# A change to a kernel

A Trainium2 kernel in Tile. Each change is traced through the code before it is run; then its result is given, and at the end why.

## The inputs

From the reference program:

~~~python
kernel_name = 'mk_recurrent_d1_jaxref_r4_2a51d3'
~~~

The reference program's inputs, by name, type and shape:

~~~text
L0_attn_x: float32 [8, 512, 512]
L0_attn_Wq: float32 [512, 256]
L0_attn_Wk: float32 [512, 256]
L0_attn_Wkg1: float32 [512, 16]
L0_attn_Wkg2: float32 [16, 256]
L0_attn_bkg2: float32 [256]
L0_attn_Wv: float32 [512, 512]
L0_attn_Wg: float32 [512, 512]
L0_attn_bg: float32 [512]
L0_attn_Wo: float32 [512, 512]
L0_attn_ln1_w: float32 [512]
L0_attn_ln2_w: float32 [512]
L0_attn_W1: float32 [512, 1408]
L0_attn_W3: float32 [512, 1408]
L0_attn_W2: float32 [1408, 512]
L0_ffn_U: float32 [8, 512, 64]
L0_ffn_V: float32 [8, 64, 512]
L0_ffn_W1: float32 [512, 512]
L0_ffn_b1: float32 [512]
L0_ffn_W2: float32 [512, 8]
L0_ffn_b2: float32 [8]
~~~

## The kernel

This version passes the check below. Parts that the changes do not touch are left out, as marked.

~~~python
import math
from contextlib import ExitStack
import numpy as np
import concourse.bass as bass
import concourse.tile as tile
from concourse import mybir
from concourse.bass import ds
from concourse._compat import with_exitstack
F32 = mybir.dt.float32
F32R = mybir.dt.float32r
BF16 = mybir.dt.bfloat16
I32 = mybir.dt.int32
# ... lines 13 to 15 left out
PSUM = bass.MemoryType.PSUM
DRAM = bass.MemoryType.DRAM
P = 128
NB = 8
L = 512
D = 512
NCH = NB * L // P
NBLK = NCH // 2
KC = D // P
DQ = 256
NH = 16
HD = 32
NR = 16
NE = 8
FF = 1408
NF = FF // P
# ... lines 32 to 43 left out
):
# ... lines 45 to 64 left out
    const = ctx.enter_context(tc.tile_pool(name="const", bufs=1))
# ... lines 66 to 69 left out
    mask, ln2 = cb[:, :P], cb[:, P + DQ :]
# ... lines 71 to 78 left out
    flag = const.tile([1, 1], F32, name="flag")
    flag_i = const.tile([1, 1], I32, name="flag_i")
    def run(sch):
        sch.sort(key=lambda e: e[0])
        with tc.manual_schedule():
            for _, fn in sch:
                fn()
    w2ctx = ExitStack()
    w2p = w2ctx.enter_context(tc.tile_pool(name="w2p", bufs=1, side="right", reuse_waits="tile"))
# ... lines 88 to 91 left out
    def load_w2(sch, t, step, pl):
# ... lines 93 to 97 left out
        def dma():
            r["raw"] = pl.tile([P, D], F32, tag="raw", name="raw", bufs=4)
            sync.dma_start(out=r["raw"], in_=src[k * P : (k + 1) * P, :])
        def scale():
            if sc is not None:
                dve.tensor_scalar(r["raw"], r["raw"], sc[:, k : k + 1], None, ALU.mult)
# ... lines 104 to 113 left out
            dve.tensor_tensor(lo, r["raw"], hi.bitcast(F32), ALU.subtract)
        sch.append((t, dma))
        for d, fn in ((13.8, scale), (19.2, mean), (19.5, center), (21.2, lambda: act.copy(hi, r["raw"])), (23.3, split)):
# ... lines 117 to 119 left out
    a2 = p1.enter_context(tc.tile_pool(name="a2", bufs=2))
    psT = p1.enter_context(tc.tile_pool(name="psT", bufs=2, space=PSUM))
    psM = p1.enter_context(tc.tile_pool(name="psM", bufs=4, space=PSUM))
    psS = p1.enter_context(tc.tile_pool(name="psS", bufs=2, space=PSUM))
    T1 = 25.45
    def bank(pl, name):
        return pl.tile([P, 512], F32, tag="b", name=name)
# ... lines 127 to 138 left out
    def weight_ops(sch):
        raws = {}
        def dma(src, w, k, tag):
            def go():
                if tag == "rr":
                    if k % 2 == 0:
                        raws["rr"] = a2.tile([P, 2, 512], F32, tag=tag, name="raw", bufs=1)
                    r = raws["rr"][:, k % 2]
                else:
                    r = a2.tile([P, 512], F32, tag=tag, name="raw", bufs=4 if tag == "raw" else 2)
# ... lines 149 to 153 left out
        def lo(w, k):
            return lambda: dve.tensor_tensor(w[1][:, k], raws[id(w), k], w[0][:, k].bitcast(F32), ALU.subtract)
        def lo_f1(w, k):
            e = pool if k > 1 else dve
            return lambda: e.tensor_tensor(w[1][:, k], raws[id(w), k], w[0][:, k].bitcast(F32), ALU.subtract)
# ... lines 159 to 164 left out
        def qk_lo(w, k):
            def go():
                for q, sc in ((0, ln1), (1, ln1k)):
                    c = slice(q * DQ, (q + 1) * DQ)
                    dve.scalar_tensor_tensor(w[1][:, k, c], raws[id(w), k][:, c], sc[:, k : k + 1],
                                             w[0][:, k, c].bitcast(F32), ALU.mult, ALU.subtract)
            return go
        for src, w, tags, td, th, tl, fh, fl in (
            (F1, F1w, ("raw",) * 4, -29.0, (-14.2, -14.1, -13.0, -12.8), (-13.0, -12.4, -12.9, -12.75), hi, lo_f1),
            (Wqk, QKw, ("va", "va", "rr", "rr"), -28.4, (0.5, 1.9, 3.3, 3.6), (1.1, 2.5, 3.65, 3.8), qk_hi, qk_lo),
            (VT, Vw, ("vh", "vh", "vl", "vl"), -20.0, (5.0, 7.0, 7.1, 7.2), (7.145, 7.146, 7.18, 7.2), hi, lo),
            (Ur, Uw, ("raw",) * 4, -6.0, (T1 + 4.0, T1 + 5.2, T1 + 6.6, T1 + 7.4), (T1 + 4.6, T1 + 5.8, T1 + 7.2, T1 + 8.0), hi, lo),
        ):
            for k in range(KC):
                sch.append((td + 0.1 * k, dma(src, w, k, tags[k])))
                sch.append((th[k], fh(w, k)))
                sch.append((tl[k], fl(w, k)))
# ... lines 182 to 185 left out
        def g1l():
            dve.tensor_tensor(g1st[:, :, :, 1, :], b3(g1raw), g1st[:, :, :, 0, :].bitcast(F32), ALU.subtract)
        def f2s():
            act.copy(f2st[:, :, 0, :], f2raw)
            dve.tensor_tensor(f2st[:, :, 1, :], f2raw, f2st[:, :, 0, :].bitcast(F32), ALU.subtract)
            act.copy(g2st, g2raw[:96])
            dve.tensor_tensor(g2st[64:96], g2raw[64:96], g2st[64:96].bitcast(F32), ALU.subtract)
        sch.append((-29.4, lambda: sync.dma_start(out=ca, in_=pk_a)))
        sch.append((-28.5, lambda: sync.dma_start(out=cc, in_=pk_c)))
        sch.append((-18.0, lambda: sync.dma_start(out=cb, in_=pk_b)))
        sch.append((-7.0, lambda: dve.tensor_scalar(ln1k, ln1, KSCALE, None, ALU.mult)))
        sch.append((-0.9, lambda: act.copy(ones2, ones[:2, :96])))
        sch.append((-14.5, g1s))
        sch.append((-13.1, g1l))
        sch.append((-1.0, f2s))
    def ffn_block(sch, b, B):
# ... lines 202 to 204 left out
        def at(o, fn, o_end=None, o_beg=None, o_b1=None):
            if end and o_end is not None:
                o = o_end
            if b == 0 and o_beg is not None:
                o = o_beg
            if b == 1 and o_b1 is not None:
                o = o_b1 - T1
            sch.append((base + o, fn))
        r2b = r2_all[:, 2 * b : 2 * b + 2]
        def x_load():
            c["x"] = []
            for j in range(2):
# ... lines 217 to 219 left out
                c["x"].append(xt)
        def x_stats(js):
# ... lines 222 to 230 left out
            dve.tensor_scalar(c["ve"][:, s], c["mv"][:, s, 1], EPS, None, ALU.add)
# ... lines 232 to 234 left out
        def x_norm(js):
            for j in js:
                dve.tensor_scalar(c["x"][j], c["x"][j], c["mv"][:, j, 0:1], c["rs"][:, j : j + 1],
                                  ALU.subtract, ALU.mult)
        def x_ve():
# ... lines 240 to 242 left out
            dve.tensor_scalar(t, t, EPS, None, ALU.add)
# ... lines 244 to 248 left out
        def r2_lo():
            dve.tensor_tensor(c["r2s"][:, :, 1], r2b, c["r2s"][:, :, 0].bitcast(F32), ALU.subtract)
# ... lines 251 to 282 left out
        def trans(key, src, j):
            def go():
                pt = c[key, j] = bank(psT, "p" + key)
                s = c[src][j]
                for k in range(KC):
                    nc.tensor.transpose(pt[:, k * P : (k + 1) * P], s[:, k * P : (k + 1) * P], ident)
            return go
# ... lines 290 to 296 left out
        def x_lo(j):
            def go():
                s = slice(j * P, (j + 1) * P)
                dve.tensor_tensor(c["xl"][:, :, s], c["xT", j].rearrange("p (k t) -> p k t", k=KC),
                                  c["xh"][:, :, s].bitcast(F32), ALU.subtract)
            return go
        for j in range(2):
            at(-T1 + 15.95 + 0.44 * j, trans("xT", "x", j), None, -13.25 + 0.1 * j, 11.3 + 0.01 * j)
# ... lines 305 to 319 left out
        def z1l():
            dve.tensor_tensor(c["zs"][32:64], c["zf"][32:64], c["zs"][32:64].bitcast(F32), ALU.subtract)
# ... lines 322 to 325 left out
        for e in range(KC):
            def h_mm(e=e):
# ... lines 328 to 330 left out
                if e % 2 == 0:
                    c["ph"] = bank(psM, "ph")
# ... lines 333 to 336 left out
            def h_relu(e=e):
                c["hr", e] = a2.tile([P, 2 * P], F32, tag="hr", name="hr")
                act.activation(c["hr", e], c["ph", e], AF.Relu, bias=b1c[:, e : e + 1], scale=1.0)
            def h_hi(e=e):
                act.copy(c["hh"][:, e], c["hr", e])
            def h_lo(e=e):
                dve.tensor_tensor(c["hl"][:, e], c["hr", e], c["hh"][:, e].bitcast(F32), ALU.subtract)
# ... lines 344 to 352 left out
        def z_min():
            c["z"] = a2.tile([P, 2, 2, P], F32, name="z", bufs=1)
            for y in range(2):
                dve.tensor_scalar(c["z"][:, y].rearrange("p j t -> p (j t)"), c["pz"][:, y * 2 * P : (y + 1) * 2 * P],
                                  bkc[:, y : y + 1], 0.0, ALU.add, ALU.min)
        def z_abs():
            c["zt"] = a2.tile([P, 4, P], F32, tag="zt", name="zt", bufs=1)
            for y in range(2):
                act.activation(c["zt"][:, 2 * y : 2 * y + 2].rearrange("p j t -> p (j t)"),
                               c["pz"][:, y * 2 * P : (y + 1) * 2 * P], AF.Abs, bias=bkc[:, y : y + 1], scale=1.0)
        def z_exp():
            act.activation(c["zt"], c["zt"], AF.Exp, scale=-1.0)
        def z_g():
            z = c["z"] = c["z"].rearrange("p y j t -> p (y j) t")
            dve.tensor_tensor(z, z, c["zt"], ALU.subtract)
        def z_tot():
            z = c["z"]
            t = a2.tile([P, 4], F32, name="ztot", bufs=1)
            dve.tensor_reduce(t, z, AX.X, ALU.add)
            dve.scalar_tensor_tensor(z[:, :, 0], t, -0.5, z[:, :, 0], ALU.mult, ALU.add)
        def z_cum():
            c["cu"] = a2.tile([P, 4, P], F32, tag="zt", name="cu", bufs=1)
            for m in range(4):
                dve.tensor_tensor_scan(c["cu"][:, m], ones, c["z"][:, m], 0.0, ALU.mult, ALU.add)
# ... lines 377 to 384 left out
        def lg_mm():
            pl = c["pl"] = bank(psS, "pl")
            for k in range(KC):
                w = f2st[:, k].rearrange("p a e -> p (a e)")
                mm(pl[:16, : 2 * P], w, c["hh"][:, k], start=(k == 0), stop=False)
                mm(pl[:16, : 2 * P], w, c["hl"][:, k], start=False, stop=(k == KC - 1))
        def lg_copy():
            c["lg"] = a2.tile([16, 2 * P], F32, name="lg", bufs=1)
            act.copy(c["lg"], c["pl"][:16, : 2 * P])
# ... lines 394 to 400 left out
        def lg_max():
            l2 = c["l2"]
            al = c["al"] = a2.tile([P, 2, NE], F32, name="al")
            dve.tensor_tensor(al, l2[:, :, 0, :], l2[:, :, 1, :], ALU.add)
            dve.tensor_tensor(al, al, b2c[:, None, :].to_broadcast([P, 2, NE]), ALU.add)
            m = c["m"] = a2.tile([P, 2], F32, name="smx")
            dve.tensor_reduce(m, al, AX.X, ALU.max)
            dve.tensor_tensor(al, al, m[:, :, None].to_broadcast([P, 2, NE]), ALU.subtract)
        def lg_sum():
            al, m = c["al"], c["m"]
            dve.tensor_reduce(m, al, AX.X, ALU.add)
# ... lines 412 to 420 left out
        def qk_mm(a):
            ps = c["pqk", a] = bank(psM, "pqk")
# ... lines 423 to 427 left out
        def e_exp():
            for nm, sc in (("ep", 1.0 / 16.0), ("em", -1.0 / 16.0)):
                c[nm] = a2.tile([P, 2, 2, P], F32, name=nm, bufs=1)
                act.activation(c[nm].rearrange("p y j t -> p (y j) t"), c["cu"], AF.Exp, scale=sc)
# ... lines 432 to 442 left out
        def sp_1():
            c["rr"] = a2.tile([P, 2, 512], F32, tag="rr", name="rr", bufs=1)
            dve.tensor_tensor(c["rr"], qkv(), c["sp"][:, :, 0], ALU.subtract)
            dve.tensor_copy(c["sp"][:, :, 1], c["rr"])
        def sp_2():
            pool.tensor_tensor(c["sp"][:, :, 2], c["rr"], c["sp"][:, :, 1], ALU.subtract)
# ... lines 449 to 479 left out
        for j in range(2):
            def vx_mm(j=j):
                ps = c["pvx", j] = bank(psM, "pvx")
# ... lines 483 to 494 left out
            def v_lo(j=j):
                c["vl", j] = a2.tile([P, KC, P], F32R, tag="vl", name="vl")
                dve.tensor_tensor(c["vl", j], c["vT", j].rearrange("p (k t) -> p k t", k=KC),
                                  c["vh", j].bitcast(F32), ALU.subtract)
            def f_mm(j=j):
                ps = c["pf", j] = bank(psM, "pf")
# ... lines 501 to 511 left out
            at(T1 + 6.1 + 0.44 * j, trans("vT", "va", j), 21.2 + 0.01 * j)
# ... lines 513 to 518 left out
    sch, B = [], {}
# ... lines 520 to 524 left out
    def steepness():
# ... lines 526 to 529 left out
        dve.tensor_reduce(flag, pt[:1, :P], AX.X, ALU.min)
        dve.tensor_scalar(flag, flag, DECAY_MIN, None, ALU.is_lt)
        dve.tensor_tensor(ee_all, e_all[:, : NCH - 1], e_all[:, 1:], ALU.mult)
    sch.append(((NBLK - 1) * T1 + 27.0, steepness))
    def warm_up():
        z = a2.tile([P, 2 * P], F32, tag="hr", name="warm")
        dve.memset(z, 0.0)
        zb = z.bitcast(BF16)
        ps = bank(psM, "warm")
        for _ in range(12):
            mm(ps, zb[:, :P], zb, start=True, stop=True)
    sch.append((-30.0, warm_up))
    run(sch)
    p1.close()
    p3x = ExitStack()
    p3a = p3x.enter_context(tc.tile_pool(name="p3a", bufs=1, reuse_waits="tile"))
    p2 = ExitStack()
# ... lines 547 to 554 stand in the diff
    T2 = 12.8
    X = NCH * T2
    def gla_chunk(sch, i, C):
        c = C[i] = {}
        first = i % 4 == 0
        last = i % 4 == 3
        r2 = r2_all[:, i : i + 1]
        r2sq = r2sq_all[:, i : i + 1]
        base = i * T2
        v3 = lambda t: t.rearrange("p (h e) -> p h e", e=HD)
        def at(o, fn, o_end=None, o_pre=None):
            if i == NCH - 1 and o_end is not None:
                o = o_end
            if i == NCH - 2 and o_pre is not None:
# ... lines 569 to 575 stand in the diff
            c["qs"] = a2.tile([96, NE, 2, P], BF16, tag="qs", name="qs", bufs=2)
            v = sp_d[i // 2][i % 2].rearrange("s a (c h) y t -> s a c (h y t)", c=NR)
            for dst, a, slots in ((c["ks"], 1, KSLOT), (c["qs"], 0, QSLOT)):
                n = 0
                for s0, step, cnt in slots:
                    src = v[s0 : s0 + cnt, a] if step else v[s0 : s0 + 1, a].to_broadcast([cnt, NR, 2 * NE * P])
                    sync.dma_start(out=dst[n * NR : (n + cnt) * NR].rearrange("p h y t -> p (h y t)"), in_=src)
                    n += cnt
        def load_k():
            if not last:
                c["kt"] = a2.tile([P, DQ], F32, tag="kt", name="kt", bufs=2)
                sync.dma_start(out=c["kt"], in_=kt_d[i // 2][i % 2])
            if not first:
                c["qc"] = a2.tile([P, 2, P], F32, tag="qc", name="qc", bufs=2)
                sync.dma_start(out=c["qc"], in_=qc_d[i // 2][i % 2])
        at(-T2 + (-5.0 if i == 1 else 3.0), load_x)
        at(-T2 + 4.5, load_s)
        at(-T2 + 6.5, load_k)
        def trans(src):
            def go():
                c["pt"] = psT.tile([P, 512], F32, tag="b", name="pt")
                for k in range(KC):
                    nc.tensor.transpose(c["pt"][:, k * P : (k + 1) * P], c[src][:, k * P : (k + 1) * P], ident)
            return go
        def thi(key, bufs):
            def go():
                c[key + "h"] = a2.tile([P, KC, P], F32R, tag=key + "h", name=key + "h", bufs=bufs)
                act.copy(c[key + "h"], c["pt"].rearrange("p (k t) -> p k t", k=KC))
            return go
        def tlo(key, bufs):
            def go():
                c[key + "l"] = a2.tile([P, KC, P], F32R, tag=key + "l", name=key + "l", bufs=bufs)
                dve.tensor_tensor(c[key + "l"], c["pt"].rearrange("p (k t) -> p k t", k=KC),
                                  c[key + "h"].bitcast(F32), ALU.subtract)
            return go
        def proj(key, x, w):
            def go():
                ps = c[key] = psM.tile([P, 512], F32, tag="b", name=key)
# ... lines 614 to 616 left out
        at((6.3, 2.65, 4.85, 6.52, 6.55, 9.1)[min(i, 5)] - T2, trans("xn"))
        at((6.9, 3.22, 4.9, 6.53, 8.1, 9.6)[min(i, 5)] - T2, thi("x", 2))
        at((7.5, 3.23, 5.95, 6.9, 8.56, 10.6)[min(i, 5)] - T2, tlo("x", 2))
        at(0.0, proj("pv", "x", w2t["v"]))
        def v_a():
            c["v"] = a2.tile([P, D], F32, tag="v", name="v")
            act.activation(c["v"], c["pv"], AF.Copy, scale=r2sq)
        def v_b():
            c["vs"] = a2.tile([P, 3, D], BF16, tag="vs", name="vs", bufs=2)
            act.activation(c["vs"][:, 0], c["pv"], AF.Copy, scale=r2sq)
        def v_c():
            c["rv"] = a2.tile([P, D], F32, tag="rv", name="rv")
            dve.tensor_tensor(c["rv"], c["v"], c["vs"][:, 0], ALU.subtract)
# ... lines 630 to 633 left out
        at((4.0, 10.0, 8.1, 8.1, 10.15)[min(i, 4)], lambda: pool.tensor_tensor(c["vs"][:, 2], c["rv"], c["vs"][:, 1], ALU.subtract), 10.0)
        for y in range(2):
            def sc(y=y):
                ps = c["psc", y] = psC.tile([P, NE, P], F32, tag="b", name="psc")
# ... lines 638 to 643 left out
                c["at", y] = a2.tile([P, 3, NE, P], BF16, tag="at", name="at", bufs=3)
                act.copy(c["at", y][:, 0], c["am", y])
            def rr(y=y):
                (pool if i > 1 or (i, y) == (1, 0) else dve).tensor_tensor(c["am", y], c["am", y], c["at", y][:, 0], ALU.subtract)
            def a1(y=y):
                act.copy(c["at", y][:, 1], c["am", y])
            def a3(y=y):
                dve.tensor_tensor(c["at", y][:, 2], c["am", y], c["at", y][:, 1], ALU.subtract)
# ... lines 652 to 658 left out
        def g_a():
            c["gt"] = a2.tile([P, D], F32, tag="gt", name="gt", bufs=2)
            dve.scalar_tensor_tensor(c["gt"], c["pg"], r2, bgc, ALU.mult, ALU.add)
        at((8.53, 11.0, 6.95, 8.53)[min(i, 3)], g_a)
        at(11.9 if i else T2 + 7.15, lambda: act.activation(c["gt"], c["gt"], AF.Silu))
        if not last:
            def kvm():
                c["pk"] = psK.tile([P, 2, DQ], F32, tag="b", name="pk")
# ... lines 667 to 671 left out
            def kvs():
                if not first:
                    dve.tensor_tensor(c["kv"], c["kv"], C[i - 1]["Sn"], ALU.add)
            def kvn():
                c["Sn"] = a2.tile([P, 2, DQ], F32, tag="S", name="S", bufs=2)
                for y in range(2):
                    act.activation(c["Sn"][:, y], c["kv"][:, y], AF.Copy, scale=ee_all[:, i, y : y + 1])
            at(9.55, kvm)
            at(T2 + 0.9, kve)
            at(T2 + 1.5, kvs)
            at(T2 + (2.1, 6.06, 5.6, 2.1)[min(i, 3)], kvn)
        def inter():
            if not first:
                for y in range(2):
                    mm(c["po"][:, y, :, 0], c["qc"][:, y], C[i - 1]["Sn"][:, y].rearrange("p (h e) -> p h e", e=HD),
                       start=False, stop=True, skip_group_check=True)
        def av(y):
            def go():
                if y == 0:
                    c["po"] = psO.tile([P, 2, NE, 2, HD], F32, tag="b", name="po")
                a, vs = c["at", y], c["vs"]
                for hh in range(NE):
                    h = y * NE + hh
                    cs = slice(h * HD, (h + 1) * HD)
                    o = c["po"][:, y, hh]
# ... lines 697 to 699 left out
                for hh in range(NE):
                    cs = slice((y * NE + hh) * HD, (y * NE + hh + 1) * HD)
                    mm(c["po"][:, y, hh, 0], a[:, 0, hh], vs[:, 2, cs], start=False, stop=first and hh == NE - 1,
                       skip_group_check=True)
            return go
        at(T2 + 3.5, av(0), T2 + 1.0)
        at(T2 + 4.4, av(1), T2 + 1.9)
        at(T2 + 5.65, inter, T2 + 2.8)
        def n_o1():
            c["o1"] = a2.tile([P, 2, NE, HD], F32, tag="o1", name="o1")
            act.activation(c["o1"], c["po"][:, :, :, 1], AF.Copy, scale=r2)
        def n_oc():
            c["oc"] = a2.tile([P, D], F32, tag="oc", name="oc")
            dve.scalar_tensor_tensor(c["oc"].rearrange("p (y h e) -> p y h e", y=2, h=NE), c["po"][:, :, :, 0], r2, c["o1"],
                                     ALU.mult, ALU.add)
        def n_sq():
            c["sq"] = a2.tile([P, D], F32, tag="o1", name="sq")
            act.activation(c["sq"], c["oc"], AF.Square)
        def n_yg():
            c["yg"] = a2.tile([P, D], F32, tag="yg", name="yg")
            dve.tensor_tensor(c["yg"], c["oc"], c["gt"], ALU.mult)
        def n_vr():
            c["vr"] = a2.tile([P, NH], F32, tag="vr", name="vr", bufs=2)
            dve.tensor_reduce(c["vr"], v3(c["sq"]), AX.X, ALU.add)
            dve.tensor_scalar(c["vr"], c["vr"], 1.0 / HD, EPS, ALU.mult, ALU.add)
        def n_rs():
            c["rs"] = a2.tile([P, NH], F32, tag="rs", name="rs", bufs=2)
            pool.tensor_tensor(c["rs"], c["vr"], neghalf, ALU.pow)
        def n_y():
            c["y"] = c["yg"]
            pool.tensor_tensor(v3(c["y"]), v3(c["yg"]), c["rs"][:, :, None].to_broadcast([P, NH, HD]), ALU.mult)
# ... lines 731 to 759 stand in the diff
    NSB = 4
    TA, TW = 9.1, 5.22
# ... lines 762 to 768 stand in the diff
    rows128 = lambda d, i: d[i * P : (i + 1) * P, :]
    S, Bm = [{} for _ in range(NSB)], {}
    def x_prep(sch, s, times, dS):
        c = S[s]
        c["R"] = {}
        def x_load(t):
            def go():
                c["mx", t] = p3a.tile([P, D], F32, tag="mx", name="mx", bufs=2)
                sync.dma_start(out=c["mx", t], in_=x2_d[8 * s + t])
            return go
        def x_sq(t):
            def go():
                c["ms", t] = p3a.tile([P, 1], F32, tag="ms", name="ms", bufs=2)
                if t % 4 not in c["R"]:
                    c["R"][t % 4] = p3a.tile([P, 8, 2, P], F32, tag="R", name="R", bufs=4)
                sq = c["R"][t % 4][:, 4:6].rearrange("p a b t -> p (a b t)")
                act.activation(sq, c["mx", t], AF.Square, accum_out=c["ms", t])
            return go
        def x_ms(t):
            return lambda: dve.tensor_scalar(c["ms", t], c["ms", t], 1.0 / D, EPS, ALU.mult, ALU.add)
        def x_r(t):
            return lambda: pool.tensor_tensor(c["ms", t], c["ms", t], neghalf[:, :1], ALU.pow)
        def x_n(t):
            return lambda: dve.tensor_scalar(c["mx", t], c["mx", t], c["ms", t], None, ALU.mult)
        def x_T(t):
            def go():
                pt = c["mpt", t] = (d2p["T"].tile([P, 512], F32, tag="T", name="mpt") if s else psT.tile([P, 512], F32, tag="b", name="mpt"))
                for k in range(KC):
                    nc.tensor.transpose(pt[:, k * P : (k + 1) * P], c["mx", t][:, k * P : (k + 1) * P], ident)
            return go
        def x_R(t):
            def go():
# ... lines 801 to 812 stand in the diff
            for u, fn in zip(times(n), (x_load(t), x_sq(t), x_ms(t), x_r(t), x_n(t), x_T(t), x_R(t))):
                sch.append((u, fn))
            if t > 3:
                for i, d in enumerate(dS):
                    sch.append((u + d, x_S(t - 4, i)))
    def a_conv(sch, s, m, p, th, tl, eng):
        c = S[s]
        r = lambda: c["R"][p][:, SLOT[m]]
        cs = slice(p * P, (p + 1) * P)
        def hi():
            if m not in c:
                pl, tag = (w2p, HOME[m]) if m in HOME else (p3a, "S1")
                c[m] = pl.tile([P, 2, 2, 512], F32R, tag=tag, name=m)
            act.copy(c[m][:, 0, :, cs], r())
        def lo():
            eng.tensor_tensor(c[m][:, 1, :, cs], r(), c[m][:, 0, :, cs].bitcast(F32), ALU.subtract)
        sch.append((th, hi))
        sch.append((tl, lo))
    def b_ops(sch, g, times):
# ... lines 832 to 845 stand in the diff
            dve.tensor_tensor(t[:, 2], w[:, 1], w[:, 0], ALU.subtract)
            dve.tensor_tensor(t[:, 1], w[:, 1], t[:, 0], ALU.subtract)
            dve.tensor_tensor(t[:, 3], w[:, 3], t[:, 1], ALU.subtract)
        def part(n):
            return (c["raw"][:, 1:], slice(0, 3)) if n == 0 else (c["t"], slice(3, 7))
        def hi(n):
            def go():
                if n == 0:
                    pl = d2p["d2"] if g % 2 else p3a
                    for j in "hl":
                        c[j] = pl.tile([P, 7, 2 * P], F32R, tag=f"b{j}{g % 2}", name=f"b{j}")
                src, s = part(n)
                act.copy(c["h"][:, s], src)
            return go
        def lo(n):
            def go():
                src, s = part(n)
                pool.tensor_tensor(c["l"][:, s], src, c["h"][:, s].bitcast(F32), ALU.subtract)
            return go
# ... lines 865 to 871 stand in the diff
                if a == "A11":
                    e["X"] = psK.tile([P, 512], F32, tag="b", name="X")
# ... lines 874 to 880 stand in the diff
                    ah, al = c[a][:, 0, k], c[a][:, 1, k]
                    mm(o, bh, ah, start=start and k == 0, stop=False, skip_group_check=True)
                    mm(o, bh, al, start=False, stop=False, skip_group_check=True)
# ... lines 884 to 890 stand in the diff
        def p1c():
            act.copy(tmp("P1"), e["X"])
        def u2():
            dve.tensor_tensor(tmp("U2"), e["P1"], e["Y"], ALU.add)
        def sa1():
            if f == 0:
                c["u"] = d2p["d2"].tile([P, NF, 2, 512], F32, tag="u", name="u")
            act.activation(u(0), e["X"], AF.Silu)
        def u3():
            dve.tensor_tensor(tmp("U3"), e["P1"], e["Y"], ALU.add)
        def c22():
            dve.tensor_tensor(e["U3"], e["U3"], e["Z"], ALU.add)
        def c21():
            dve.tensor_tensor(e["P1"], e["P1"], e["Y"], ALU.add)
        def sa2():
            act.activation(u(1), e["P1"], AF.Silu)
        def c12():
# ... lines 908 to 950 stand in the diff
            return go
        for o, fn in ((-TW, w_dma), (-3.6, w_hi), (-3.0, w_lo), (-TW + 0.1, u_hi(0)), (-TW + 0.2, u_lo(0)), (-2.5, u_hi(1)),
                      (-2.4, u_lo(1)), (0.0, wo(0)), (2.6, wo(1))):
            sch.append((t0 + o, fn))
    def f_ops(sch, s, t, tl, tw):
        c = S[s]
        i = 8 * s + t
        end = s == NSB - 1
        e = {}
        def f_load():
            if t % 2 == 0:
                c["fr"] = p3a.tile([P, 4, 512], F32, tag="R", name="fr", bufs=4)
            k = 2 * (t % 2)
            e["xg"], e["fg"] = c["fr"][:, k], c["fr"][:, k + 1]
            e["fx"] = p3a.tile([P, D], F32, tag="mx", name="fx", bufs=2)
            sync.dma_start(out=e["xg"], in_=x2_d[i])
            sync.dma_start(out=e["fg"], in_=f_d[i])
            sync.dma_start(out=e["fx"], in_=rows128(x_f, i))
        def f_silu():
            act.activation(e["fg"], e["fg"], AF.Silu)
        def f_mul():
            pool.tensor_tensor(e["xg"], e["xg"], e["fg"], ALU.mult)
            pool.tensor_tensor(e["xg"], e["xg"], e["fx"], ALU.add)
        def f_o():
            dve.tensor_tensor(e["fg"], c["po", t], e["fg"], ALU.mult)
        def f_s():
            (dve if end and t > 5 else pool).tensor_tensor(e["xg"], e["xg"], e["fg"], ALU.add)
        def f_st():
            sync.dma_start(out=rows128(out_f, i), in_=e["xg"])
        for u, fn in ((tl, f_load), (tl + 3.3, f_silu), (tl + 3.9, f_mul), (tw - 5.2 + 0.65 * (t + 1), f_o),
                      (tw - 4.6 + 0.65 * (t + 1), f_s), (tw - 3.0 + (1.25 if not end else 0.65) * (t + 1), f_st)):
# ... lines 982 to 1015 stand in the diff
    steep = nc.values_load(flag_i[0:1, 0:1], min_val=0, max_val=1)
    with tc.If(steep > 0):
        with ExitStack() as ps:
            exact_path(ps, tc, x, Wqk, Wkg1, Wkg2, bkg2, Wv, Wg, bg, Wo, W123, c_ind,
                       f_all, ident, ln1, ln1k, ln2, bd, neghalf, out)
def exact_path(ctx, tc, x, Wqk, Wkg1, Wkg2, bkg2, Wv, Wg, bg, Wo, W123, c_ind,
               f_all, ident, ln1, ln1k, ln2, bd, neghalf, out):
    nc = tc.nc
    sync, act, dve, pool, mm = nc.sync, nc.scalar, nc.vector, nc.gpsimd, nc.tensor.matmul
    wp = ctx.enter_context(tc.tile_pool(name="xw", bufs=1))
    sb = ctx.enter_context(tc.tile_pool(name="xs", bufs=1))
    tp = ctx.enter_context(tc.tile_pool(name="xt", bufs=2))
    psA = ctx.enter_context(tc.tile_pool(name="xpa", bufs=4, space=PSUM))
    psO = ctx.enter_context(tc.tile_pool(name="xpo", bufs=1, space=PSUM))
    def bank():
        return psA.tile([P, 512], F32, tag="b", name="xb")
    def load(src, n, scale, name):
        w = wp.tile([P, KC, n], F32, name=name)
        sync.dma_start(out=w, in_=src.rearrange("(k p) n -> p k n", p=P))
        if scale is not None:
            for k in range(KC):
                dve.tensor_scalar(w[:, k], w[:, k], scale[:, k : k + 1], None, ALU.mult)
# ... lines 1038 to 1053 left out
    w13 = wp.tile([P, 2, NF, KC, P], F32, name="xw13")
    w2 = wp.tile([P, NF, D], F32, name="xw2")
    for f in range(NF):
# ... lines 1057 to 1060 left out
    for k in range(KC):
        dve.tensor_scalar(w13[:, :, :, k], w13[:, :, :, k], ln2[:, k : k + 1], None, ALU.mult)
# ... lines 1063 to 1078 left out
    with tc.For_i(0, NB, 1) as b:
# ... lines 1080 to 1084 left out
        for t in range(4):
# ... lines 1086 to 1093 left out
            dve.tensor_scalar(r[:, 0:1], mv[:, 1:2], EPS, None, ALU.add)
# ... lines 1095 to 1097 left out
            dve.tensor_scalar(r[:, 1:2], r[:, 1:2], EPS, None, ALU.add)
            rsqrt(r[:, 1:2], 1)
            dve.tensor_scalar(xt, xt, mv[:, 0:1], r[:, 0:1], ALU.subtract, ALU.mult)
# ... lines 1101 to 1111 left out
        po = [psO.tile([P, 512], F32, tag=f"o{t}", name=f"xo{t}") for t in range(4)]
        for y in range(2):
# ... lines 1114 to 1120 left out
            dve.tensor_scalar(z, pz, bkc[:, y : y + 1], None, ALU.add)
            act.activation(aT, z, AF.Abs)
            act.activation(aT, aT, AF.Exp, scale=-1.0)
            act.activation(aT, aT, AF.Ln, bias=1.0)
            dve.scalar_tensor_tensor(aT, z, 0.0, aT, ALU.min, ALU.subtract)
            act.activation(aT, aT, AF.Exp, scale=1.0 / 16.0)
            for eh in range(2):
# ... lines 1128 to 1133 left out
                for el in range(NR):
# ... lines 1135 to 1140 left out
                    dve.tensor_tensor_scan(sc, aT, kv, 0.0, ALU.mult, ALU.add)
                    dve.tensor_tensor(sc, sc, qT, ALU.mult)
                    for t in range(4):
                        o = po[t].rearrange("p (y h e) -> p y h e", y=2, h=NE)[:, y, :, e]
# ... lines 1145 to 1147 left out
        for t in range(4):
# ... lines 1149 to 1152 left out
            dve.tensor_tensor(gt, pg, bgc, ALU.add)
            act.activation(gt, gt, AF.Silu)
            pv = po[t].rearrange("p (h e) -> p h e", e=HD)
            mu = tp.tile([P, NH], F32, name="xmu")
            dve.tensor_reduce(mu, pv, AX.X, ALU.add)
            dve.tensor_scalar(mu, mu, 1.0 / HD, None, ALU.mult)
            oc = tp.tile([P, NH, HD], F32, tag="kv", name="xoc")
            dve.tensor_tensor(oc, pv, mu[:, :, None].to_broadcast([P, NH, HD]), ALU.subtract)
            sq = tp.tile([P, NH, HD], F32, tag="sc", name="xsq")
            dve.tensor_tensor(sq, oc, oc, ALU.mult)
            dve.tensor_reduce(mu, sq, AX.X, ALU.add)
            dve.tensor_scalar(mu, mu, 1.0 / HD, EPS, ALU.mult, ALU.add)
# ... lines 1165 to 1173 left out
            dve.tensor_tensor(xs[:, t], pw, xs[:, t], ALU.add)
# ... lines 1175 to 1177 left out
            dve.tensor_scalar(ms, ms, 1.0 / D, EPS, ALU.mult, ALU.add)
# ... lines 1179 to 1182 left out
        for f in range(NF):
# ... lines 1184 to 1190 left out
            for t in range(4):
                mm(pm[t], u[:, t * P : (t + 1) * P], w2[:, f], start=(f == 0), stop=(f == NF - 1))
        for t in range(4):
# ... lines 1194 to 1200 left out
            dve.tensor_tensor(s, pm[t], s, ALU.add)
            dve.tensor_tensor(s, s, ft, ALU.mult)
            dve.tensor_tensor(s, s, xt, ALU.add)
            sync.dma_start(out=ob[rows, :], in_=s)
_CHP = np.arange(DQ).reshape(2, NE, NR).transpose(0, 2, 1).reshape(-1)
def _prepare(inputs):
# ... lines 1207 to 1218 left out
    w123 = [A(n).reshape(KC, P, NF, P).transpose(2, 1, 0, 3).reshape(NF, P, KC * P) for n in ("W3", "W1")]
    return {
# ... lines 1221 to 1229 left out
        "W123": np.concatenate(w123 + [A("W2").reshape(NF, P, D)], axis=2),
        "Ur": Fn("U").transpose(0, 2, 1).reshape(D, D),
        "VT": Fn("V").reshape(D, D).T,
# ... lines 1233 to 1235 left out
        "pk_c": np.concatenate([ones, np.tile(g2, (P // NR, 1)), bk.reshape(2, P).T, rows(Fn("b1")), rep(Fn("b2")),
# ... lines 1237 to 1239 left out
def kernel(**inputs):
# ... lines 1241 to 1245 left out
    for name, a in _prepare(inputs).items():
        a = np.ascontiguousarray(a)
        arrays[f"in_{name}_dram"] = a
        args.append(nc.dram_tensor(f"in_{name}_dram", a.shape, mybir.dt.from_np(a.dtype), kind="ExternalInput").ap())
    args.append(nc.dram_tensor("out_0_dram", (NB, L, D), F32, kind="ExternalOutput").ap())
# ... lines 1251 to 1254 left out
~~~

## The check

Each version is built for the chip and then run in the instruction-level simulator with its race detector on. The run must end, and the outputs must be finite and agree with the reference within bounds. A version can fail by a data race, a semaphore race, a deadlock, NaN or inf, wrong values, a read of memory that it has not written, or a refusal by the build. The simulator fills memory that was never written with NaN and refuses most reads of bytes that still belong to an earlier tile. Tile gives a tile its slot at its first write; tiles of one tag take their slots in the order in which the code first writes them, while other ready work may be reordered; a deadlock over slots is found when the kernel is built.

## Change 1, to the kernel above

~~~diff
--- before.py
+++ after.py
@@ -547,8 +547,8 @@
     a2 = p2.enter_context(tc.tile_pool(name="b2", bufs=1, reuse_waits="tile"))
     psK = p3x.enter_context(tc.tile_pool(name="qsK", bufs=1, space=PSUM, reuse_waits="tile"))
     psM = p3x.enter_context(tc.tile_pool(name="qsM", bufs=2, space=PSUM, reuse_waits="tile"))
+    psC = p3x.enter_context(tc.tile_pool(name="qsC", bufs=1, space=PSUM, reuse_waits="tile"))
     psT = p2.enter_context(tc.tile_pool(name="qsT", bufs=1, space=PSUM, reuse_waits="tile"))
-    psC = p2.enter_context(tc.tile_pool(name="qsC", bufs=1, space=PSUM, reuse_waits="tile"))
     psO = p2.enter_context(tc.tile_pool(name="qsO", bufs=1, space=PSUM, reuse_waits="tile"))
     bdv = bd.rearrange("p h e -> p (h e)")[:, None, :].to_broadcast([P, 2, DQ])
     maskb = mask[:, None, :].to_broadcast([P, NE, P])
@@ -569,7 +569,10 @@
                 o = o_pre
             sch.append((base + o, fn))
         def load_x():
-            c["xn"] = a2.tile([P, D], F32, tag="xn", name="xn", bufs=4)
+            if i == NCH - 1:
+                c["xn"] = p3a.tile([P, D], F32, tag="mx", name="xn", bufs=2)
+            else:
+                c["xn"] = a2.tile([P, D], F32, tag="xn", name="xn", bufs=4)
             sync.dma_start(out=c["xn"], in_=xn_d[i])
         def load_s():
             c["ks"] = a2.tile([96, NE, 2, P], BF16, tag="ks", name="ks", bufs=2)
@@ -731,29 +734,30 @@
         at(T2 + (6.55 if i else 4.45), n_o1, T2 + 3.7)
         at(T2 + (7.1 if i else 4.6), n_oc, T2 + 4.2)
         at(T2 + (8.0 if i else 5.915), n_sq, T2 + 4.8)
-        at(T2 + (7.7 if i else 10.905), n_yg, T2 + 4.8)
+        at(T2 + (7.7 if i else 10.905), n_yg, T2 + 5.05)
         at(T2 + (8.55 if i else 5.955), n_vr, T2 + 5.4)
         at(T2 + (10.05 if i else 10.05), n_rs, T2 + 6.1)
         at(T2 + (10.1 if i else 10.91), n_y, T2 + 9.1)
-        at(2 * T2 + (6.0, 5.7, 5.7, 2.6)[min(i, 3)], trans("y"), T2 + 11.8, 2 * T2 + 3.6)
-        at(2 * T2 + (6.05, 6.0, 6.0, 3.8)[min(i, 3)], thi("y", 1), T2 + 12.3, 2 * T2 + 4.3)
-        at(2 * T2 + (6.1, 6.3, 6.3, 5.3)[min(i, 3)], tlo("y", 1), T2 + 12.8, 2 * T2 + 4.75)
+        at(2 * T2 + (6.0, 5.7, 5.7, 2.6)[min(i, 3)], trans("y"), T2 + 11.8, 2 * T2 + 4.7)
+        at(2 * T2 + (6.05, 6.0, 6.0, 3.8)[min(i, 3)], thi("y", 1), T2 + 12.3, 2 * T2 + 4.75)
+        at(2 * T2 + (6.1, 6.3, 6.3, 5.3)[min(i, 3)], tlo("y", 1), T2 + 12.8, 2 * T2 + 5.0)
         at(2 * T2 + 10.4, proj("pw", "y", w2t["o"]), T2 + 14.8, 2 * T2 + 6.6)
         def x2():
-            if i >= NCH - 2:
+            if i == NCH - 1:
+                c["x2"] = c["xn"]
+            elif i == NCH - 2:
                 c["x2"] = p3a.tile([P, D], F32, tag="mx", name="x2", bufs=2)
             else:
                 c["x2"] = a2.tile([P, D], F32, tag="x2", name="x2")
             dve.tensor_tensor(c["x2"], c["pw"], c["xn"], ALU.add)
         def x2_store():
             sync.dma_start(out=x2_d[i], in_=c["x2"])
-        at(2 * T2 + 13.05, x2, T2 + 17.4, 2 * T2 + 9.3)
+        at(2 * T2 + 13.05, x2, T2 + 15.1, 2 * T2 + 12.9)
         if i >= NCH - 2:
-            sch3.append((X + 12.0, x2_store))
+            sch.append((X + (15.5 if i == NCH - 1 else 13.0), x2_store))
         else:
             at(2 * T2 + 14.5, x2_store)
     bgc = a2.tile([P, D], F32, name="bgc")
-    sch3 = []
     sch, C = [(-2.0 * T2, lambda: sync.dma_start(out=bgc, in_=bg.partition_broadcast(P)))], {}
     for i in range(NCH):
         gla_chunk(sch, i, C)
@@ -762,7 +766,7 @@
     TB = NF * (TA + TW)
     base3 = X + 17.5
     d2p = {}
-    SLOT = {"A11": 2, "A12": 3, "A22": 1, "S1": 4, "S2": 5, "S3": 6, "S4": 7}
+    SLOT = {"A11": 2, "A12": 3, "A22": 0, "S1": 5, "S2": 4, "S3": 6, "S4": 7}
     HOME = {"A11": "wvh", "S2": "wvl", "A12": "wgh", "S3": "wgl", "A22": "woh", "S4": "wol"}
     ORDER = ("A11", "S2", "A12", "S3", "S1", "A22", "S4")
     BM = {"B22": 0, "B11": 1, "B21": 2, "T1": 3, "T2": 4, "T3": 5, "T4": 6}
@@ -801,12 +805,12 @@
                 r = c["R"][t % 4][:, 2:4] if t < 4 else c["R"][t % 4][:, 0:2]
                 r = r.rearrange("p a b t -> p (a b) t")
                 for k in range(KC):
-                    act.activation(r[:, k], c["mpt", t][:, k * P : (k + 1) * P], AF.Copy, scale=ln2[:, k : k + 1])
+                    act.activation(r[:, k if t < 4 else k ^ 2], c["mpt", t][:, k * P : (k + 1) * P], AF.Copy, scale=ln2[:, k : k + 1])
             return go
         def x_S(p, n):
             def go():
                 r = c["R"][p]
-                o, a, b, op = ((4, 0, 1, ALU.add), (6, 2, 0, ALU.subtract), (5, 4, 2, ALU.subtract), (7, 3, 5, ALU.subtract))[n]
+                o, a, b, op = ((5, 1, 0, ALU.add), (6, 2, 1, ALU.subtract), (4, 5, 2, ALU.subtract), (7, 3, 4, ALU.subtract))[n]
                 dve.tensor_tensor(r[:, o], r[:, a], r[:, b], op)
             return go
         for n, t in enumerate((0, 4, 1, 5, 2, 6, 3, 7)):
@@ -832,14 +836,17 @@
         f = g % NF
         c = Bm[g] = {}
         def dma():
-            if g:
-                c["raw"] = d2p["d2"].tile([P, 4, 2 * P], F32, tag="br", name="br", bufs=2)
+            if g > 1:
+                c["raw"] = d2p["br"].pop() if d2p["br"] else d2p["d2"].tile([P, 1024], F32, tag="br", name="br", bufs=2)
+                c["raw"] = c["raw"].rearrange("p (a m) -> p a m", a=4)
+            elif g == 1:
+                c["t"], c["raw"] = (S[0]["R"][p][:, 1:5].rearrange("p a b t -> p a (b t)") for p in (2, 3))
             else:
                 c["all"] = p3a.tile([P, 8, 2 * P], F32, tag="R", name="br0", bufs=4)
                 c["raw"], c["t"] = c["all"][:, :4], c["all"][:, 4:]
             sync.dma_start(out=c["raw"].rearrange("p a m -> p (a m)"), in_=W123[f, :, :1024])
         def adds():
-            if g:
+            if g > 1:
                 c["t"] = d2p["d2"].tile([P, 4, 2 * P], F32, tag="bt", name="bt")
             w, t = c["raw"], c["t"]
             dve.tensor_tensor(t[:, 0], w[:, 0], w[:, 2], ALU.subtract)
@@ -865,7 +872,8 @@
         for u, fn in zip(times, (dma, adds, hi(0), hi(1), lo(0), lo(1))):
             sch.append((u, fn))
     def ab_ops(sch, s, f, t0):
-        c, b = S[s], Bm[s * NF + f]
+        g = s * NF + f
+        c, b = S[s], Bm[g]
         e = {}
         def prod(dst, a, m, start):
             def go():
@@ -874,7 +882,7 @@
                 if a == "S2":
                     e["Y"] = psM.tile([P, 512], F32, tag="b", name="Y")
                 if a == "S1":
-                    e["Z"] = d2p["T"].tile([P, 512], F32, tag="Z", name="Z")
+                    e["Z"] = d2p["T"].tile([P, 512], F32, tag="Z", name="Z") if g else psC.tile([P, 2, 512], F32, tag="b", name="Z")[:, 0]
                 o, i = e[dst], BM[m]
                 for k in range(2):
                     bh, bl = (b[j][:, i, k * P : (k + 1) * P] for j in "hl")
@@ -884,7 +892,11 @@
                     mm(o, bl, ah, start=False, stop=k == 1, skip_group_check=True)
             return go
         def tmp(n):
-            e[n] = d2p["d2"].tile([P, 512], F32, tag=n, name=n)
+            if g:
+                e[n] = d2p["d2"].tile([P, 512], F32, tag=n, name=n)
+            else:
+                p, o = {"P1": (0, 1), "U2": (0, 3), "U3": (1, 1)}[n]
+                e[n] = c["R"][p][:, o : o + 2].rearrange("p a b t -> p (a b t)")
             return e[n]
         def u(h):
             return c["u"][:, f, h]
@@ -908,43 +920,52 @@
             dve.tensor_tensor(e["U2"], e["U2"], e["Z"], ALU.add)
         def gate(h):
             return lambda: dve.tensor_tensor(u(h), u(h), e["U3" if h else "U2"], ALU.mult)
-        for o, fn in (
-            (0.0, prod("X", "A11", "B11", True)), (1.3, prod("Y", "S2", "T2", True)), (2.6, prod("X", "A12", "B21", False)),
-            (3.9, prod("Y", "S3", "T3", False)), (5.2, prod("Z", "S1", "T1", True)), (6.5, prod("Y", "A22", "T4", False)),
-            (7.8, prod("Z", "S4", "B22", False)),
-            (1.35, p1c), (2.65, u2), (3.95, sa1), (5.25, u3), (6.55, c22), (7.85, c21), (8.6, sa2),
-            (9.15, c12), (9.2, gate(1)), (9.25, gate(0)),
-        ):
+        ops = (prod("X", "A11", "B11", True), prod("Y", "S2", "T2", True), prod("X", "A12", "B21", False),
+               prod("Y", "S3", "T3", False), prod("Z", "S1", "T1", True), prod("Y", "A22", "T4", False),
+               prod("Z", "S4", "B22", False), p1c, u2, sa1, u3, c22, c21, sa2, c12, gate(1), gate(0))
+        times = (0.0, 1.3, 2.6, 3.9, 5.2, 6.5, 7.8, 1.35, 2.65, 3.95, 5.25, 6.55, 7.85, 8.6, 9.15, 9.2, 9.25)
+        if g == 0:
+            o = X - t0
+            times = [o + x for x in (3.1, 8.0, 5.5, 12.5, 9.0, 15.3, 15.4, 3.75, 8.1, 14.92, 12.95, 12.96, 15.41, 15.5, 15.51, 15.6, 15.7)]
+        elif g == 1:
+            o = X - t0
+            times = [o + x for x in (15.0, 15.7, 15.6, 15.9, 15.8, 16.0, 16.1, 15.1, 15.71, 15.65, 15.91, 15.95, 16.01, 16.05, 16.15, 16.2, 16.3)]
+        for o, fn in zip(times, ops):
             sch.append((t0 + o, fn))
     def wo_ops(sch, s, f, t0):
         c = S[s]
         e = {}
-        d2 = d2p["d2"]
         def w_dma():
-            e["w"] = d2.tile([P, 512], F32, tag="w2r", name="w2r")
+            e["w"] = d2p["w2r"].pop() if d2p["w2r"] else d2p["d2"].tile([P, 512], F32, tag="w2r", name="w2r")
             sync.dma_start(out=e["w"], in_=W123[f, :, 1024:])
         def w_hi():
-            e["wh"] = d2.tile([P, 512], F32R, tag="w2h", name="w2h", bufs=2)
+            e["wh"] = d2p["d2"].tile([P, 512], F32R, tag="w2h", name="w2h", bufs=2)
             act.copy(e["wh"], e["w"])
         def w_lo():
-            e["wl"] = d2.tile([P, 512], F32R, tag="w2l", name="w2l", bufs=2)
+            e["wl"] = d2p["d2"].tile([P, 512], F32R, tag="w2l", name="w2l", bufs=2)
             dve.tensor_tensor(e["wl"], e["w"], e["wh"].bitcast(F32), ALU.subtract)
         def u_hi(h):
             def go():
-                e["uh", h] = d2.tile([P, 512], F32R, tag="uh", name="uh", bufs=3)
+                e["uh", h] = d2p["d2"].tile([P, 512], F32R, tag="uh", name="uh", bufs=3)
                 act.copy(e["uh", h], c["u"][:, f, h])
             return go
         def u_lo(h):
             def go():
-                e["ul", h] = d2.tile([P, 512], F32R, tag="ul", name="ul", bufs=3)
+                e["ul", h] = d2p["d2"].tile([P, 512], F32R, tag="ul", name="ul", bufs=3)
                 dve.tensor_tensor(e["ul", h], c["u"][:, f, h], e["uh", h].bitcast(F32), ALU.subtract)
             return go
         def wo(h):
             def go():
                 if f == 0:
                     for t in range(4 * h, 4 * h + 4):
-                        pl, tag = ((psK, "b"), (psM, "b"), (psM, "b"), "o0", "Z", "T", "o1", "o2")[t] if t < 3 else (d2p["T"], (0, 0, 0, "o0", "Z", "T", "o1", "o2")[t])
-                        c["po", t] = pl.tile([P, 512], F32, tag=tag, name=f"mo{t}")
+                        if t == 2:
+                            pair = psC.tile([P, 2, 512], F32, tag="b", name="mo23")
+                        if t in (2, 3):
+                            c["po", t] = pair[:, t - 2]
+                        else:
+                            pl, tag = {0: (psK, "b"), 1: (psM, "b"), 4: (psM, "b"), 5: (d2p["T"], "o"),
+                                       6: (d2p["T"], "Z"), 7: (d2p["T"], "T")}[t]
+                            c["po", t] = pl.tile([P, 512], F32, tag=tag, name=f"mo{t}")
                 for t in range(4):
                     s_ = slice(t * P, (t + 1) * P)
                     mm3(c["po", 4 * h + t], e["uh", h][:, s_], e["ul", h][:, s_], e["wh"], e["wl"], f == 0, f == NF - 1)
@@ -982,34 +1003,37 @@
             sch.append((u, fn))
     x_prep(sch, 0, lambda n: [(13.0 + n) * T2 + o for o in (-6.0, 1.0, 1.1, 3.0, 5.35, T2 - 0.05, T2 + 0.3)], (0.9, 0.9, 0.9, 0.9))
     b_ops(sch, 0, [11.0 * T2 + o for o in (0.0, 8.0, 9.0, 9.3, 9.8, T2)])
-    run(sch)
-    p2.close()
     p3 = ExitStack()
-    d2p["d2"] = p3.enter_context(tc.tile_pool(name="d2", bufs=1, reuse_waits="tile"))
-    d2p["T"] = p3.enter_context(tc.tile_pool(name="rsT", bufs=1, space=PSUM, reuse_waits="tile"))
-    for n, m in enumerate(ORDER):
+    def turn():
+        p2.close()
+        d2p["d2"] = p3.enter_context(tc.tile_pool(name="d2", bufs=1, reuse_waits="tile"))
+        for tag, n, w in (("br", 2, 1024), ("w2r", 1, 512)):
+            d2p[tag] = [d2p["d2"].tile([P, w], F32, tag=tag, name=tag, bufs=n) for _ in range(n)]
+        d2p["T"] = p3.enter_context(tc.tile_pool(name="rsT", bufs=1, space=PSUM, reuse_waits="tile"))
+    sch.append((X + 14.9, turn))
+    for m, th, tl in zip(ORDER, (0.0, 4.85, 0.9, 5.5, 4.9, 15.0, 15.2), (0.3, 6.0, 1.5, 6.2, 6.1, 15.05, 15.25)):
         for p in range(4):
-            a_conv(sch3, 0, m, p, base3 + 1.3 * n - 5.0 + 0.1 * p, base3 + 1.3 * n - 4.5 + 0.1 * p, dve)
+            a_conv(sch, 0, m, p, X + th + 0.01 * p, X + tl + 0.01 * p, dve)
     for s in range(NSB):
         Bs = base3 + s * TB
         Ws = Bs + NF * TA
         for f in range(NF):
             t0 = Bs + TA * f
-            ab_ops(sch3, s, f, t0)
+            ab_ops(sch, s, f, t0)
             g = s * NF + f + 1
             if g < NSB * NF:
-                b_ops(sch3, g, [t0 + o for o in (-8.6, 3.4, 2.0, 4.8, 2.8, 5.8)])
+                b_ops(sch, g, [t0 + o for o in (-8.6, 3.4, 2.0, 4.8, 2.8, 5.8)] if g > 1 else [X + o for o in (9.0, 11.0, 14.91, 14.93, 14.92, 14.94)])
         for f in range(NF):
-            wo_ops(sch3, s, f, Ws + TW * f)
+            wo_ops(sch, s, f, Ws + TW * f)
         for t in range(8):
-            f_ops(sch3, s, t, Ws + 18.0 + 3.6 * t, Ws + NF * TW)
+            f_ops(sch, s, t, Ws + 18.0 + 3.6 * t, Ws + NF * TW)
         if s < NSB - 1:
-            x_prep(sch3, s + 1, lambda n: [Bs + TA * (n + 1) + o for o in (0.0, 4.0, 7.9, 8.0, TA + 1.9, TA + 3.85, TA + 4.85)],
+            x_prep(sch, s + 1, lambda n: [Bs + TA * (n + 1) + o for o in (0.0, 4.0, 7.9, 8.0, TA + 1.9, TA + 3.85, TA + 4.85)],
                    (1.1, 2.4, 3.7, TA - 2.95))
             for k in range(28):
-                a_conv(sch3, s + 1, ORDER[k % 7], k // 7, Ws + 0.3 + 0.6 * k, Ws + 0.7 + 0.6 * k, pool if k % 2 else dve)
-    sch3.append((base3 + NSB * TB - 20.0, lambda: dve.tensor_copy(flag_i, flag)))
-    run(sch3)
+                a_conv(sch, s + 1, ORDER[k % 7], k // 7, Ws + 0.3 + 0.6 * k, Ws + 0.7 + 0.6 * k, pool if k % 2 else dve)
+    sch.append((base3 + NSB * TB - 20.0, lambda: dve.tensor_copy(flag_i, flag)))
+    run(sch)
     p3.close()
     p3x.close()
     w2ctx.close()
~~~

### Trace

1. Hunks in order.
- psC ("qsC", tag "b") moves from `p2` to `p3x`.
- load_x of chunk 31 takes p3a tag "mx" in place of a2 "xn".
- Tail times of chunks 30 and 31 change; x2 of 31 becomes in-place on `xn`; the stores go to `sch`.
- SLOT, x_R (`k ^ 2`) and x_S renumber the R slots.
- b_ops g=1 takes `raw` and `t` from R[3], R[2]; g>1 pops preallocated "br".
- ab_ops g=0 takes Z from psC and P1/U2/U3 from R[0], R[1]; g=0 and g=1 get own times.
- wo_ops reads d2p late; `mo2`/`mo3` share one psC tile, and rsT drops to tags T, Z, o.
- `turn` closes p2 and opens d2 and rsT within the one merged run; a_conv times change.

2. Constants: NCH = 8*512/128 = 32, T2 = 12.8, X = 32*T2. Chunk 31 has base + T2 = X; chunk 30 has base + 2*T2 = X.

3. PSUM banks. Before `turn`: psK 1, psM 2, psC 2 ([P,8,128] fp32 is 4096 bytes), psT 1, psO 2 ([P,2,8,2,32] is 4096 bytes): 8. After: 1+2+2 plus Z, T, o: 8. Stack order is psK, psM, psC, then psT, psO, so closing p2 takes off the top. SBUF tags of d2 keep their sizes, and a2 does not grow.

4. Is the renumbering consistent? For t<4, r is slots 2:4: A11=2, A12=3. For t>=4, r is slots 0:2 and index `k ^ 2` puts k=0,1 at 2,3, that is slot 1 (A21), and k=2,3 in slot 0 (A22). x_S: 5 = 1+0 (S1 = A21+A22), 6 = 2-1 (S3 = A11-A21), 4 = 5-2 (S2 = S1-A11), 7 = 3-4 (S4 = A12-S2). SLOT says A22 0, S1 5, S2 4, S3 6, S4 7. The old formulas match under the swaps 0/1 and 4/5. The x_sq scratch at 4:6 is overwritten by x_S later. Values agree.

5. Are the R slots dead when g=0 reuses them? P1 takes R[0] 1:3 at X+3.75; A11 (slot 2) has its lo by X+0.33, and slot 1 is read only by x_S near 20*T2. U2 takes R[0] 3:5 at X+8.1; A12 lo ends at X+1.53, S2 lo at X+6.03. U3 takes R[1] 1:3 at X+12.95, likewise dead. Slots 0 and 7, still needed at X+15.0 to X+15.28, are outside all of them. Shape [P,2,2,128] flattens to 512.

6. g=1: `[:, 1:5]` of R[2] and R[3] is [P,4,256], the old shape of `t` and `raw`. The DMA at X+9.0 overwrites slots 1..4 of R[3]; their last conversion is S2 lo at X+6.03. adds at X+11.0 writes R[2], equally free. hi(0) 14.91, lo(0) 14.92, hi(1) 14.93, lo(1) 14.94 come after `turn` at 14.9, so `d2p["d2"]` exists. The first g=1 product is at 15.0.

7. g=0 product order against the old one. X: A11 3.1, p1c 3.75, A12 5.5, sa1 14.92. Y: S2 8.0, u2 8.1, S3 12.5, u3 12.95, A22 15.3, c21 15.41. Z: S1 9.0, c22 12.96, S4 15.4, c12 15.51. sa2 15.5, gates 15.6 and 15.7. Every partial read falls between the same two products as before. Conversions: S2 6.03<8.0, A12 1.53<5.5, S3 6.23<12.5, S1 6.13<9.0, A22 15.08<15.3, S4 15.28<15.4.

8. g=1: A11 15.0, p1c 15.1, A12 15.6, sa1 15.65; S2 15.7, u2 15.71, S1 15.8, S3 15.9, u3 15.91, c22 15.95, A22 16.0, c21 16.01, sa2 16.05, S4 16.1, c12 16.15. Also consistent. sa1 of g=0 at 14.92 allocates `u` before g=1 uses it.

9. Is any PSUM slot asked for before its holder's last use is issued? psK: X0 ends at sa1 14.92, X1 at 15.0. psM: pw30 at X+6.6, read at 12.9; Y0 at 8.0 is the second slot until 15.41; pw31 at 14.8 takes pw30's slot, read at 15.1; Y1 at 15.7 finds one free. Before that, pw29 (X-2.4) is read at X+0.25. psC: the last chunk's scores feed av(1) at X+1.9, Z0 comes at 9.0 and ends at 15.51, mo23 far later. No cycle.

10. Tail of 30 and 31, with the single "yg" slot: trans y30 at X+4.7 reads it, n_yg of 31 writes at X+5.05. psT: thi 4.75, tlo 5.0, next trans at 11.8. "o1": n_oc at 4.2, sq at 4.8. yh of 30 is used by pw30 at 6.6, before thi 12.3. That reads safely.

11. "mx", two slots: the s=0 loads end around 21*T2; xn31 at 30*T2+3; x2 of 30 at X+12.9, stored at 13.0; x2 of 31 is elementwise in place at 15.1 after pw31, stored at 15.5. The next load is at base3+TA = X+26.6. x2_d[30] and [31] are reloaded only by s=3.

12. Does anything use p2 after `turn` (X+14.9)? pw31, reading yh and yl, is at 14.8. x2 of 30, reading a2's xn, is at 12.9. x2 of 31 at 15.1 reads psM and p3a only. x2_store of chunk 29 is at X+1.7. Lines 638-643 and 652-658 are left out, but their results feed av (X+1.9) and g_a (X-4.27). Nothing printed is late.

13. w2p reuse: wvh/wvl after pv31 (X-12.8); wgh at X+0.9 and wgl at X+5.5 after pg31 (before g_a); woh at X+15.0 and wol at 15.2 after pw31 at 14.8. Each follows its reader.

14. Preallocated "br": `pop()` hands out the second tile first, to g=2, then the first to g=3. The slot comes at first write, so g=4 (DMA at Bs+2*TA+0.5) gets g=2's slot, finished at Bs+TA+5.8. `p (a m) -> p a m` gives [P,4,256]. w2r is one tile popped once, then fresh ones. Both lists are filled in `turn`, before X+18.0.

15. wo: t=2 creates `pair` and t=3 in the same call uses it; each half is its own 2 KiB bank. The PSUM page of the Trainium skill says a first matmul clears bits only in its own bank, so the two accumulations do not disturb each other. For h=1, t=4 takes psM's second slot, 5..7 take o, Z, T; Z of f=10 was read at Ws+0.05, before Ws+2.6.

16. Late binding: wo_ops no longer reads `d2p["d2"]` at build of the list; `Bm[1]` is set before ab_ops f=1; `X - t0` lists are evaluated at once, so reusing `o` is harmless.

17. Weighing: no fault found. The riskiest new access is the g=1 DMA into R[3] slots 1..4, closed by S2's `6.0` lo time against `X + 9.0`. Left open is opening and closing pools inside the manual schedule, which no printed line forbids. The forecast is a pass.

Verdict before the run: it passes the check (chance of passing: 83 in 100).

### Result

The version passed the check.

## Why change 1 passed

A near version deadlocked:

~~~text
DeadlockException: Deadlock detected!
Tile pt_11904 (needed by I-11905, InstMatmult from kernel.py::598) is waiting for a slot of tag 'b' of pool 'qsT' (bufs=1); all of that tag's slots are held by pt_11849.
Tile qc_12035 (needed by I-12036, InstDMACopy from kernel.py::590) is waiting for a slot of tag 'qc' (without tag= or offset=, a tile's tag is its name) of pool 'b2' (bufs=2); all of that tag's slots are held by qc_11626, qc_11817.
If the tiles on a line above must be live at the same time, raise bufs= for their tag or give some of them another tag.
  line 1267, in kernel: with _tile.TileContext(nc) as tc:
~~~

From that version to this one (the hunks that bear on the fault; 10 others are left out):

~~~diff
--- before.py
+++ after.py
@@ -732,14 +735,16 @@
         at(T2 + (7.1 if i else 4.6), n_oc, T2 + 4.2)
         at(T2 + (8.0 if i else 5.915), n_sq, T2 + 4.8)
-        at(T2 + (7.7 if i else 10.905), n_yg, T2 + 4.8)
+        at(T2 + (7.7 if i else 10.905), n_yg, T2 + 5.05)
         at(T2 + (8.55 if i else 5.955), n_vr, T2 + 5.4)
         at(T2 + (10.05 if i else 10.05), n_rs, T2 + 6.1)
         at(T2 + (10.1 if i else 10.91), n_y, T2 + 9.1)
         at(2 * T2 + (6.0, 5.7, 5.7, 2.6)[min(i, 3)], trans("y"), T2 + 11.8, 2 * T2 + 4.7)
-        at(2 * T2 + (6.05, 6.0, 6.0, 3.8)[min(i, 3)], thi("y", 1), T2 + 12.3, 2 * T2 + 4.5)
+        at(2 * T2 + (6.05, 6.0, 6.0, 3.8)[min(i, 3)], thi("y", 1), T2 + 12.3, 2 * T2 + 4.75)
         at(2 * T2 + (6.1, 6.3, 6.3, 5.3)[min(i, 3)], tlo("y", 1), T2 + 12.8, 2 * T2 + 5.0)
         at(2 * T2 + 10.4, proj("pw", "y", w2t["o"]), T2 + 14.8, 2 * T2 + 6.6)
         def x2():
-            if i >= NCH - 2:
+            if i == NCH - 1:
+                c["x2"] = c["xn"]
+            elif i == NCH - 2:
                 c["x2"] = p3a.tile([P, D], F32, tag="mx", name="x2", bufs=2)
             else:
~~~

The tightest place is the y transpose of chunk 30. `trans`, `thi` and `tlo` share one entry, `c["pt"]`, which each closure reads when its scheduled turn comes. This version places `trans("y")` at X+4.7, `thi("y", 1)` at `2 * T2 + 4.75` and `tlo` at X+5.0, so `thi` finds the y tile.

The near version had `thi` at `2 * T2 + 4.5`, before `trans` at 4.7. There `c["pt"]` still named chunk 30's xn transpose, made at 30*T2-3.7. That late read kept the only `qsT` slot taken. The next y transpose, chunk 28's at 30*T2+2.6, needs the slot and stands earlier in the schedule.

The message fits: `pt_11904` waits on `pt_11849`, likely these two. The `qc` line looks like a knock-on: chunk 31's load waits on slots likely held by chunks 29 and 30, and `inter` of 29 (30*T2+5.65) is queued behind the blocked transpose. The message does not name the chunks.

The rule comes from the code (late lookup in `c`) and the message (one slot, still held). The starting kernel was safe with 3.6, 4.3 and 4.75.

On a chip. No chip run of this version is shown, and a pass in the simulator leaves that open.

The trace in hindsight. The forecast was right. Step 10 came nearest: it lists thi 4.75, tlo 5.0 and the next trans, but never says that `thi` must follow `trans` because `c["pt"]` is rebound; step 17 names another access as riskiest.

Step 5, "read only by x_S near 20*T2", is false: slot 1 is read at 15*T2+1.2 for R[0] and 17*T2+1.2 for R[1]. Step 11, "the s=0 loads end around 21*T2", is false: the last load is at 20*T2-6.0; its tile's transpose is at 21*T2-0.05. Step 14, "g=2's slot, finished at Bs+TA+5.8", is false: 5.8 is `lo(1)`, which reads `c["t"]`; the last read of g=2's "br" tile is in `adds`, at Bs+TA+3.4. All three conclusions survive.

Steps 9, 12 and 13 partly rest on left-out lines (score code, pg). The result settles the doubt in step 17 about pools opened inside the manual schedule.

To carry over. When scheduled closures pass a tile through a shared dictionary key, check after each retiming that the producer's time still precedes every consumer's; a consumer moved ahead reads the previous tile and, with one slot, can keep it from ever being freed.
